# A change to a kernel

A Trainium2 kernel in Tile for eight cores. Each change is traced through the code before it is run; then its result is given, and at the end why.

## The kernel

This version passes the check below.

~~~python
import math
import numpy as np
import ml_dtypes
import concourse.bass as bass
from concourse import mybir
import concourse.libnrt as libnrt
BF = mybir.dt.bfloat16
F32 = mybir.dt.float32
U16 = mybir.dt.uint16
U32 = mybir.dt.uint32
ALU = mybir.AluOpType
ACT = mybir.ActivationFunctionType
AX = mybir.AxisListType
EN = mybir.EngineType
POOL = EN.Pool
GROUPS = [list(range(8))]
NH = 8
MW = 60 * 32
LAG = 6
ZW = 0
KINDS = "CBBCBACB"
LNEXP = "natural_log_exp_and_others"
def input_shard_spec():
    return {"x": (("core_a", "core_b", "hbm"), None, None, None)}
def _bf(a):
    return np.ascontiguousarray(a).astype(ml_dtypes.bfloat16)
def _tables():
    h = np.arange(NH, dtype=np.float64)
    gam = 1.0 - 2.0 ** (-2.0 - 5.0 * h / NH)
    jr = np.arange(4)[:, None, None, None]
    j2 = np.arange(32)[None, :, None, None]
    d1 = (np.arange(60) - 28)[None, None, :, None]
    i2 = np.arange(32)[None, None, None, :]
    dist = (np.abs(d1 - jr) + np.abs(i2 - j2)).reshape(128, MW)
    mask = gam[:, None, None] ** dist[None]
    half = 1.0 / 10000.0 ** np.linspace(0.0, 1.0, 16)
    ang = np.repeat(half, 2)
    i = np.arange(32)
    n = (i[:, None] + i[None, :]).reshape(1024)
    sin = np.sin(n[None, :] * ang[:, None])
    cos = np.cos(n[None, :] * ang[:, None])
    a1 = (gam[:, None, None] ** np.abs(i[:, None] - i[None, :])[None]).sum(-1)
    rs = (a1[:, :, None] * a1[:, None, :]).reshape(NH, 1024)
    qs = 32.0 ** -0.5 / np.sqrt(rs)
    qt = np.zeros((128, 2, 2, 1024))
    for hh in range(NH):
        p = slice(32 * (hh % 4), 32 * (hh % 4) + 32)
        qt[p, hh // 4, 0] = cos * qs[hh][None]
        qt[p, hh // 4, 1] = sin * qs[hh][None]
    kt = np.stack([np.tile(cos, (4, 1)), np.tile(sin, (4, 1))], 1)
    ident = np.eye(128)
    rot = np.zeros((128, 128))
    for m in range(64):
        rot[2 * m + 1, 2 * m] = -1.0
        rot[2 * m, 2 * m + 1] = 1.0
    blk = np.kron(np.eye(4), np.ones((32, 32)))
    cen = np.eye(128) - blk / 32.0
    caus = np.where(np.arange(128)[None, :] > np.arange(128)[:, None], -1.0e30, 0.0)
    cp = np.concatenate([ident, rot, cen, blk / 32.0, caus, np.ones((128, 128))], 1)
    g8 = np.kron(np.eye(16), np.ones((8, 8))) / 8.0
    return _bf(mask), _bf(qt), _bf(kt), _bf(cp), g8.astype(np.float32)
class _Engine:
    def __init__(self, plan, key, eng):
        self.plan, self.key, self.eng = plan, key, eng
    def __getattr__(self, name):
        fn = getattr(self.eng, name)
        if name in ("dma_start", "preload_act_table_set"):
            return fn
        def call(*a, **k):
            aps = [x for x in list(a[1:]) + [v for n, v in k.items() if n != "accum_out"] if hasattr(x, "tensor")]
            outs = [a[0]] + ([k["accum_out"]] if "accum_out" in k else [])
            self.plan.op(self.key, self.plan.cost(self.key, name, a, k, aps), outs, aps)
            return fn(*a, **k)
        return call
def _free(ap):
    n = 1
    for d in list(ap.shape)[1:]:
        n *= d
    return n
class _Plan:
    def __init__(self):
        self.clk = {e: 0.0 for e in "PADG"}
        self.wr, self.acc, self.rot = {}, {}, {}
        self.last = 0.0
    def cost(self, e, name, a, k, aps):
        n = max(_free(a[0]), max([_free(x) for x in aps if len(x.shape) > 1] + [0]) if e != "P" else 0)
        if e == "P":
            if name == "transpose":
                return 0.066
            n = _free(a[2])
            c = max(0.027, n / 1950.0)
            tp = k.get("tile_position")
            if tp is not None:
                par = 128.0 / max(a[1].shape[0] if a[1].shape[0] < 128 else a[1].shape[1], 32)
                c = c / par + 0.02
            return c
        psum = any("PSUM" in str(x.space) or "PS" == str(x.space)[-2:] for x in aps + [a[0]])
        if e == "A":
            c = 0.055 + n * 0.00083
            if any(n_ in k and hasattr(k[n_], "tensor") for n_ in ("bias", "scale")):
                c += 0.1
            return c
        if e == "G":
            return 0.04 + n * (0.002 if len(aps) > 1 else 0.001)
        two = a[0].dtype == BF or a[0].dtype == U16
        rate = 0.00104
        if two and not psum and name in ("tensor_tensor", "tensor_scalar", "tensor_copy") and all(x.dtype != F32 or _free(x) == 1 for x in aps):
            rate = 0.00052 if name == "tensor_tensor" else 0.00026
        return 0.068 + n * rate
    def op(self, e, c, outs, ins):
        t = self.clk[e]
        for x in list(outs) + list(ins):
            w = self.wr.get(x.tensor.name)
            if w is not None and x.tensor.name not in self.free:
                t = max(t, w[0] + (0.2 if w[1] != e else 0.0 if e == "P" else 0.06))
        f = t + c
        self.clk[e] = f
        for x in outs:
            self.wr[x.tensor.name] = (f, e)
        for x in list(outs) + list(ins):
            n = x.tensor.name
            self.acc[n] = max(self.acc.get(n, 0.0), f)
        self.last = max(self.last, f)
    free = ()
    def track(self, tag, bufs, tile):
        n = tile[:].tensor.name
        r = self.rot.setdefault(tag, [])
        if len(r) >= bufs:
            self.wr[n] = (self.acc.get(r[-bufs], 0.0), "X")
        r.append(n)
        return tile
    def slot(self, tag, bufs, k=0):
        r = self.rot.get(tag, [])
        return self.acc.get(r[-bufs + k], 0.0) + 0.2 if len(r) >= bufs - k and bufs > k else 0.0
    def at(self, tile):
        return self.wr.get(tile[:].tensor.name, (0.0, ""))[0] + 0.2
    def delay(self, tile, t):
        self.wr[tile[:].tensor.name] = (t, "X")
class _Stream:
    def __init__(self, gen, ok=None):
        self.gen, self.ok, self.ready, self.done = gen, ok, 0.0, False
def _run(pl, streams, until=None):
    for _ in range(5000):
        if until and until():
            return
        c = [s for s in streams if not s.done and (s.ok is None or s.ok())]
        if not c:
            return
        t = pl.clk["P"]
        s = next((s for s in c if s.ready <= t + 0.05), None) or min(c, key=lambda s: s.ready)
        pl.last = 0.0
        try:
            r = next(s.gen)
            if callable(r):
                s.ok, r = r, None
            s.ready = pl.last if r is None else r
        except StopIteration:
            s.done = True
    raise RuntimeError("no end")
def kernel(tc, ins, outs):
    nc = tc.nc
    pl = _Plan()
    te, se, ve, ge = (_Engine(pl, e, g) for e, g in zip("PADG", (nc.tensor, nc.scalar, nc.vector, nc.gpsimd)))
    out = outs[0].rearrange("b h w c -> b (h w) c")
    mask_d, qt_d, kt_d, cp_d, g8_d = _tables()
    mask_d = nc.inline_tensor(mask_d, name="c_mask")
    qt_d = nc.inline_tensor(qt_d, name="c_qt")
    kt_d = nc.inline_tensor(kt_d, name="c_kt")
    cp_d = nc.inline_tensor(cp_d, name="c_pack")
    g8_d = nc.inline_tensor(g8_d, name="c_g8")
    a2_dram = nc.dram_tensor("a2_scratch", (8, 256), BF)
    w_dram = [nc.dram_tensor("w_scratch%d" % i, (8, 512), BF) for i in range(2)]
    from contextlib import ExitStack
    with ExitStack() as st:
        cst = st.enter_context(tc.sbuf_pool(name="cst", bufs=1))
        wk = st.enter_context(tc.sbuf_pool(name="wk", bufs=2))
        sm = st.enter_context(tc.sbuf_pool(name="sm", bufs=2))
        msk_cm = ExitStack()
        msk = msk_cm.enter_context(tc.sbuf_pool(name="msk", bufs=1, side="right"))
        prb_cm = ExitStack()
        prb = prb_cm.enter_context(tc.sbuf_pool(name="prb", bufs=1, side="right"))
        pro_cm = ExitStack()
        pro = pro_cm.enter_context(tc.sbuf_pool(name="pro", bufs=1))
        sml = st.enter_context(tc.psum_pool(name="sml", bufs=2))
        ndp = st.enter_context(tc.psum_pool(name="ndp", bufs=2))
        big_cm = ExitStack()
        big = big_cm.enter_context(tc.psum_pool(name="big", bufs=2))
        st.enter_context(tc.manual_schedule(engines={EN.PE, EN.Activation, EN.DVE, EN.Pool}))
        def bigt(shape, dt=F32):
            return pl.track("big", 2, big.tile(shape, dt, name="bigt", tag="big"))
        def ndt(shape, dt=F32):
            return pl.track("ndt", 2, ndp.tile(shape, dt, name="ndt", tag="ndt"))
        def smlt(shape, dt=F32):
            return pl.track("sml", 2, sml.tile(shape, dt, name="smlt", tag="sml"))
        xd = ins["x"].rearrange("b h w c -> (b h w) c").rearrange("(t p) c -> p t c", p=128)
        x_sb = cst.tile([128, 8, 256], BF, name="x_sb")
        cp = cst.tile([128, 6, 128], BF, name="cp")
        cpd = cp_d[:].rearrange("p (a b) -> p a b", a=6)
        se.dma_start(out=cp[:, 0:2], in_=cpd[:, 0:2])
        for q in range(2):
            nc.sync.dma_start(out=x_sb[:, 4 * q:4 * q + 4], in_=xd[:, 4 * q:4 * q + 4])
        ident, rot, cen, blk, caus = (cp[:, i] for i in range(5))
        ones = cp[:, 5]
        def wload(name, eng):
            t = (cst if name == "L1_attn_Wv" else prb if name in ("L0_conv_Wo", "L1_attn_Wq", "L1_attn_Wk") else pro).tile([128, 2, 256], BF, name="ld_" + name)
            eng.dma_start(out=t[:], in_=ins[name].rearrange("(o p) i -> p o i", p=128))
            return t
        wk0 = wload("L0_conv_Wk", se)
        wq0 = wload("L0_conv_Wq", se)
        g8 = pro.tile([128, 128], F32, name="g8")
        ge.dma_start(out=g8[:], in_=g8_d[:])
        ktab = pro.tile([128, 2, 1024], BF, name="ktab")
        qtab = pro.tile([128, 2, 2, 1024], BF, name="qtab")
        mask = msk.tile([128, NH, MW], BF, name="mask")
        def tabs(t, d, c):
            nc.sync.dma_start(out=t[:, :, 512 * c:512 * c + 512], in_=d[:, :, 512 * c:512 * c + 512])
        def maskload(h):
            nc.sync.dma_start(out=mask[:, h:h + 2], in_=mask_d[h:h + 2].rearrange("h p c -> p h c"))
        tabs(ktab, kt_d, 0)
        tabs(qtab[:, 0], qt_d[:, 0], 0)
        wv0 = wload("L0_conv_Wv", se)
        se.dma_start(out=cp[:, 2:6], in_=cpd[:, 2:6])
        maskload(0)
        maskload(2)
        tabs(ktab, kt_d, 1)
        tabs(qtab[:, 1], qt_d[:, 1], 0)
        maskload(4)
        maskload(6)
        tabs(qtab[:, 0], qt_d[:, 0], 1)
        tabs(qtab[:, 1], qt_d[:, 1], 1)
        wo0 = wload("L0_conv_Wo", nc.sync)
        wq1 = wload("L1_attn_Wq", nc.sync)
        wk1 = wload("L1_attn_Wk", nc.sync)
        wv1 = wload("L1_attn_Wv", nc.sync)
        wr1 = cst.tile([128, 2, 8], BF, name="wr1")
        nc.sync.dma_start(out=wr1[:], in_=ins["L1_ffn_Wr"].rearrange("(o p) e -> p o e", p=128))
        lng = prb.tile([2, 32], BF, name="lng")
        ge.dma_start(out=lng[0:1], in_=ins["L0_conv_ln_g"].rearrange("(o p) -> o p", o=1))
        ge.dma_start(out=lng[1:2], in_=ins["L0_conv_ln_b"].rearrange("(o p) -> o p", o=1))
        br = prb.tile([128, 8], BF, name="br")
        ge.dma_start(out=br[:], in_=ins["L1_ffn_br"].rearrange("(o e) -> o e", o=1).broadcast_to([128, 8]))
        names = ["b1", "g1", "be1", "m1", "v1", "b2", "g2", "be2", "m2", "v2"]
        vec = prb.tile([16, 10, 128], BF, name="vec")
        for i, n in enumerate(names):
            ge.dma_start(out=vec[:, i], in_=ins["L1_ffn_" + n].rearrange("e (k h) -> (e k) h", k=2))
        bo = prb.tile([8, 256], BF, name="bo")
        ge.dma_start(out=bo[:], in_=ins["L1_ffn_bo"][:, :])
        W1 = cst.tile([128, 8, 2, 256], BF, name="W1")
        W2 = cst.tile([128, 8, 2, 256], BF, name="W2")
        W3 = cst.tile([128, 8, 2, 256], BF, name="W3")
        for t, n in ((W2, "W2"), (W3, "Wo"), (W1, "W1")):
            for q in range(2):
                nc.sync.dma_start(out=t[:, 4 * q:4 * q + 4], in_=ins["L1_ffn_" + n][4 * q:4 * q + 4].rearrange("e (o p) h -> p e o h", p=128))
        eps = cst.tile([128, 2], F32, name="eps")
        ve.memset(eps[:, 0:1], 1e-5)
        ve.memset(eps[:, 1:2], 1e-3)
        se.preload_act_table_set(LNEXP)
        def rsqrt(o, i, e, s=1.0):
            p = o.shape[0]
            t = sm.tile([p] + list(o.shape[1:]), F32, name="rs_t")
            se.activation(t[:], i, ACT.Ln, bias=eps[:p, e:e + 1], scale=s)
            se.activation(o, t[:], ACT.Exp, scale=-0.5)
        zer = cst.tile([128, 128], BF, name="zer")
        ve.memset(zer[:].bitcast(U32), 0)
        xT = []
        bst = sm.tile([128, 2, 2, 6], F32, name="bst")
        mv = sm.tile([128, 2, 2], F32, name="mv")
        for q in range(2):
            xt = ndt([128, 2, 512], BF)
            xT.append(xt)
            for kt in range(2):
                for t in range(4):
                    te.transpose(xt[:, kt, 128 * t:128 * t + 128], x_sb[:, 4 * q + t, 128 * kt:128 * kt + 128], ident)
            for kt in range(2):
                ve.bn_stats(bst[:, kt, q], xt[:, kt])
        wq_sb = pro.tile([128, 2, 2, 2, 128], BF, name="wq_sb")
        wk_sb = pro.tile([128, 2, 2, 2, 128], BF, name="wk_sb")
        IR = cp[:, 0:2].rearrange("p a b -> p (a b)")
        for src, dst in ((wk0, wk_sb), (wq0, wq_sb)):
            ps = bigt([128, 2, 2, 256])
            for kt in range(2):
                for o in range(2):
                    te.matmul(ps[:, kt, o], src[:, o, 128 * kt:128 * kt + 128], IR, start=True, stop=True)
            se.copy(dst[:].rearrange("p a b c d -> p (a b c d)"), ps[:].rearrange("p a b c -> p (a b c)"))
        wps = smlt([128, 512])
        def warm(n):
            for _ in range(n):
                te.matmul(wps[:], zer[:], x_sb[:, 0:2].rearrange("p a b -> p (a b)"), start=True, stop=True)
        for kt in range(2):
            ve.bn_aggr(mv[:, kt], bst[:, kt])
            ve.scalar_tensor_tensor(mv[:, kt, 1:2], mv[:, kt, 0:1], mv[:, kt, 0:1], mv[:, kt, 1:2], ALU.mult, ALU.add)
        warm(4)
        gps = smlt([128, 2, 2])
        te.matmul(gps[:].rearrange("p a b -> p (a b)"), g8[:], mv[:].rearrange("p a b -> p (a b)"), start=True, stop=True)
        warm(4)
        gv = sm.tile([128, 2], F32, name="gv")
        gst = sm.tile([128, 2, 2], F32, name="gst")
        ve.tensor_copy(gst[:], gps[:])
        for kt in range(2):
            ve.scalar_tensor_tensor(gv[:, kt:kt + 1], gst[:, kt, 0:1], gst[:, kt, 0:1], gst[:, kt, 1:2], ALU.mult, ALU.subtract)
        gr = sm.tile([128, 2], F32, name="gr")
        rsqrt(gr[:], gv[:], 0, -1.0)
        gnm = sm.tile([128, 2], F32, name="gnm")
        ve.scalar_tensor_tensor(gnm[:], gst[:, :, 0], -1.0, gr[:], ALU.mult, ALU.mult)
        xn = [[pro.tile([128, 512], BF, name="xn%d%d" % (kt, c)) for c in range(2)] for kt in range(2)]
        for c in range(2):
            se.activation(xn[0][c][:], xT[c][:, 0], ACT.Identity, bias=gnm[:, 0:1], scale=gr[:, 0:1])
            ve.tensor_scalar(xn[1][c][:], xT[c][:, 1], gr[:, 1:2], gnm[:, 1:2], ALU.mult, ALU.add)
        qp = cst.tile([128, 2, 1024], BF, name="qp")
        kp = cst.tile([128, 2, 2, 1024], BF, name="kp")
        par = cst.tile([128, 2], F32, name="par")
        for q in range(4):
            ge.memset(par[32 * q:32 * q + 32, 0:1], 1.0 - q % 2)
            ge.memset(par[32 * q:32 * q + 32, 1:2], q % 2)
        def qk_proj(dst, w, tab, hg, c, fast=False):
            cs = slice(512 * c, 512 * c + 512)
            pb, pa = smlt([128, 512]), smlt([128, 512])
            for v, ps in ((1, pb), (0, pa)):
                for kt in range(2):
                    te.matmul(ps[:], w[:, kt, hg, v], xn[kt][c][:], start=kt == 0, stop=kt == 1)
            rb = pro.tile([128, 512], BF, name="rb", bufs=2)
            se.copy(rb[:], pb[:])
            ta = pro.tile([128, 512], BF, name="ta", bufs=2)
            ve.tensor_tensor(ta[:], pa[:], tab[:, 0, cs], ALU.mult)
            (ve if fast else ge).tensor_tensor(rb[:], rb[:], tab[:, 1, cs], ALU.mult)
            if not fast:
                yield
            if dst is qp:
                ve.tensor_tensor(qp[:, hg, cs], ta[:], rb[:], ALU.add)
            else:
                ve.tensor_tensor(ta[:], ta[:], rb[:], ALU.add)
                if fast:
                    ve.tensor_scalar(kp[:, 0, hg, cs], ta[:], par[:, 0:1], None, ALU.mult)
                else:
                    se.activation(kp[:, 0, hg, cs], ta[:], ACT.Copy, scale=par[:, 0:1])
                ve.tensor_scalar(kp[:, 1, hg, cs], ta[:], par[:, 1:2], None, ALU.mult)
        v_sb = cst.tile([128, 8, 256], BF, name="v_sb")
        def v_proj(j):
            ps = smlt([128, 2, 256])
            for u in range(2):
                for kt in range(2):
                    te.matmul(ps[:, u], xn[kt][j // 2][:, 128 * (2 * (j % 2) + u):128 * (2 * (j % 2) + u) + 128], wv_sb[:, kt], start=kt == 0, stop=kt == 1)
            se.copy(v_sb[:, 2 * j:2 * j + 2].rearrange("p a b -> p (a b)"), ps[:].rearrange("p a b -> p (a b)"))
        for _ in qk_proj(kp, wk_sb, ktab, 0, 0, True):
            pass
        for _ in qk_proj(qp, wq_sb, qtab[:, 0], 0, 0, True):
            pass
        wv_sb = pro.tile([128, 2, 256], BF, name="wv_sb")
        ps = smlt([128, 2, 2, 128])
        for kt in range(2):
            for o in range(2):
                te.matmul(ps[:, kt, o], wv0[:, o, 128 * kt:128 * kt + 128], cen, start=True, stop=True)
        se.copy(wv_sb[:].rearrange("p a b -> p (a b)"), ps[:].rearrange("p a b c -> p (a b c)"))
        for j in range(2):
            v_proj(j)
        have = {("k", 0, 0), ("q", 0, 0), ("v", 0), ("v", 1)}
        def proj():
            v_proj(2)
            have.add(("v", 2))
            for kind, hg, c in (("k", 0, 1), ("v", 3, 0), ("k", 1, 0), ("q", 1, 0), ("k", 1, 1), ("q", 0, 1), ("q", 1, 1)):
                if kind == "v":
                    v_proj(3)
                    have.add(("v", 3))
                    yield from prep_a()
                else:
                    yield from qk_proj(*((kp, wk_sb, ktab) if kind == "k" else (qp, wq_sb, qtab[:, hg])), hg, c)
                    have.add((kind, hg, c))
                yield
        lgb = cst.tile([128, 2], F32, name="lgb")
        woT = cst.tile([128, 2, 256], BF, name="woT")
        wqkT = prb.tile([128, 2, 2, 256], BF, name="wqkT")
        wqk = cst.tile([128, 2, 256], BF, name="wqk")
        brf = cst.tile([128, 8], F32, name="brf")
        a1 = cst.tile([128, 16], F32, name="a1")
        c1 = cst.tile([128, 16], F32, name="c1")
        nc2 = cst.tile([128, 16], F32, name="nc2")
        cw = cst.tile([8, 256], BF, name="cw")
        a2b = prb.tile([128, 8, 256], BF, name="a2b")
        aff = prb.tile([16, 4, 128], F32, name="aff")
        tv = prb.tile([16, 4, 128], F32, name="tv")
        idf = prb.tile([16, 16], F32, name="idf")
        a2bf = prb.tile([16, 128], BF, name="a2bf")
        prepped, basics = [], []
        def prep_a():
            V = {n: vec[:, i] for i, n in enumerate(names)}
            ge.tensor_copy(idf[:], cp[:16, 0, :16])
            for l in range(2):
                s = str(l + 1)
                rsqrt(tv[:, 2 * l], V["v" + s], 1)
                ge.tensor_tensor(tv[:, 2 * l + 1], V["b" + s], V["m" + s], ALU.subtract)
                yield
            for l in range(2):
                s = str(l + 1)
                ge.tensor_tensor(aff[:, 2 * l], tv[:, 2 * l], V["g" + s], ALU.mult)
                ge.tensor_tensor(tv[:, 2 * l + 1], tv[:, 2 * l + 1], aff[:, 2 * l], ALU.mult)
                ge.tensor_tensor(aff[:, 2 * l + 1], tv[:, 2 * l + 1], V["be" + s], ALU.add)
                yield
            ge.tensor_copy(a2bf[:], aff[:, 2])
            nc.sync.dma_start(out=a2_dram[:, :].rearrange("e (k h) -> (e k) h", k=2), in_=a2bf[:])
            nc.sync.dma_start(out=a2b[:].rearrange("p a b -> p (a b)"), in_=a2_dram[:, :].rearrange("e k -> (e k)").rearrange("(o n) -> o n", o=1).broadcast_to([128, 2048]))
            pl.delay(a2b, pl.last + 5.0)
            prepped.append(1)
        def prep():
            lrep = prb.tile([2, 4, 32], BF, name="lrep")
            ve.tensor_copy(lrep[:], lng[:].unsqueeze(1).broadcast_to([2, 4, 32]))
            ps = smlt([128, 2])
            te.matmul(ps[:], lrep[:].rearrange("p a b -> p (a b)"), cp[:2, 0, 0:2], start=True, stop=True)
            ve.tensor_copy(lgb[:], ps[:])
            ve.tensor_copy(brf[:], br[:])
            ps = smlt([128, 2, 2, 128])
            for o in range(2):
                for i in range(2):
                    te.matmul(ps[:, i, o], wo0[:, o, 128 * i:128 * i + 128], ident, start=True, stop=True)
            ve.tensor_copy(woT[:].rearrange("p a b -> p (a b)"), ps[:].rearrange("p a b c -> p (a b c)"))
            yield
            for n, src in enumerate((wq1, wk1)):
                ps = smlt([128, 2, 2, 128])
                for o in range(2):
                    for i in range(2):
                        te.matmul(ps[:, i, o], src[:, o, 128 * i:128 * i + 128], ident, start=True, stop=True)
                ve.tensor_copy(wqkT[:, n].rearrange("p a b -> p (a b)"), ps[:].rearrange("p a b c -> p (a b c)"))
                yield
            ps = smlt([128, 2, 256])
            for ct in range(2):
                for ht in range(2):
                    te.matmul(ps[:, ct], wqkT[:, 0, ht, 128 * ct:128 * ct + 128], wqkT[:, 1, ht], start=ht == 0, stop=ht == 1)
            ve.tensor_scalar(wqk[:].rearrange("p a b -> p (a b)"), ps[:].rearrange("p a b -> p (a b)"), 1.0 / 16.0, None, ALU.mult)
            yield
            basics.append(1)
            ps = smlt([128, 4, 16])
            for v in range(4):
                te.transpose(ps[:, v], aff[:, v], idf[:])
            ve.tensor_copy(a1[:], ps[:, 0])
            ve.tensor_copy(c1[:], ps[:, 1])
            ve.tensor_scalar(nc2[:], ps[:, 3], -1.0, None, ALU.mult)
            yield
            c2d = prb.tile([128, 8, 17], BF, name="c2d")
            ge.memset(c2d[:], 0.0)
            for k in range(2):
                ge.tensor_scalar(c2d[:, :, 8 * k], nc2[:].rearrange("p (e k) -> p e k", k=2)[:, :, k], -1.0, None, ALU.mult)
            ps = smlt([8, 256])
            cf = c2d[:].rearrange("p a b -> p (a b)")
            for e in range(8):
                for k in range(2):
                    te.matmul(ps[:], cf[:, 8 * (2 * e + k):8 * (2 * e + k) + 8], W3[:, e, k], start=(e == 0 and k == 0), stop=(e == 7 and k == 1))
                if e % 2:
                    yield
            ve.tensor_tensor(cw[:], ps[:], bo[:], ALU.add)
            yield
        GT = [None] * 4
        pl.free = {kp[:].tensor.name, qp[:].tensor.name, v_sb[:].tensor.name}
        units = [(iq, hg, jt) for iq in range(4) for hg in range(2) for jt in range(8)]
        nun = len(units)
        ret_at = [0]
        def ret_ok():
            if ret_at[0] >= nun:
                return True
            iq, hg, jt = units[ret_at[0]]
            return {("k", hg, jt // 4), ("q", hg, iq // 2), ("v", jt // 2)} <= have
        def retention():
            pas, nd, todo, mult, absq = {}, {}, [], [], []
            def tail(iq, hg):
                ndx = nd.pop((iq, hg))
                num, den = ndx[:, 0], ndx[:, 1]
                if hg == 0:
                    GT[iq] = wk.tile([128, 2, 256], BF, name="gt", bufs=3), []
                gt, ready = GT[iq]
                nb = gt[:, hg]
                se.copy(nb, num)
                dc = wk.tile([128, 256], BF, name="dc", bufs=1)
                ve.tensor_scalar(dc[:], den, 1.0, 50000.0, ALU.max, ALU.min)
                yield
                sq = wk.tile([128, 2, 256], BF, name="sq", bufs=1)
                ve.tensor_tensor(sq[:, 0], nb, nb, ALU.mult)
                ve.scalar_tensor_tensor(sq[:, 1], dc[:], 1.0e-5, dc[:], ALU.mult, ALU.mult)
                yield
                vps = smlt([128, 256])
                te.matmul(vps[:], blk, sq[:, 0], start=True, stop=False)
                te.matmul(vps[:], blk, sq[:, 1], start=False, stop=True)
                lt = wk.tile([128, 256], BF, name="lt", bufs=1)
                lf = wk.tile([128, 256], F32, name="lf", bufs=1)
                se.activation(lf[:], vps[:], ACT.Ln)
                se.activation(lt[:], lf[:], ACT.Exp, scale=-0.5)
                yield
                ve.tensor_tensor(nb, nb, lt[:], ALU.mult)
                yield
                if hg:
                    pl.clk["A"] += 2.6
                    se.activation(gt[:], gt[:], ACT.Gelu, bias=lgb[:, 1:2], scale=lgb[:, 0:1])
                    se.preload_act_table_set(LNEXP)
                    ready.append(1)
            def step_tail():
                while todo:
                    try:
                        next(todo[0])
                        return
                    except StopIteration:
                        todo.pop(0)
            for idx in range(nun + LAG):
                old = idx - LAG
                if idx < nun:
                    iq, hg, jt = units[idx]
                    S = bigt([128, 4, 256])
                    for h in (0, 2, 1, 3):
                        r = 64 * (h // 2)
                        te.matmul(S[:, h], kp[r:r + 64, h % 2, hg, 128 * jt:128 * jt + 128], qp[r:r + 64, hg, 256 * iq:256 * iq + 256], start=True, stop=True, tile_position=(r, 0))
                if old >= 0:
                    oiq, ohg, ojt = units[old]
                    if ojt == 0:
                        nd[oiq, ohg] = ndt([128, 2, 256])
                        te.matmul(nd[oiq, ohg][:].rearrange("p a b -> p (a b)"), zer[:], qp[:, 0, 0:512], start=True, stop=False)
                    ndx = nd[oiq, ohg]
                    P, A = pas.pop(old)
                    for h in range(4):
                        hh = 4 * ohg + h
                        te.matmul(ndx[32 * h:32 * h + 32, 0], v_sb[:, ojt, 32 * hh:32 * hh + 32], P[:, h], start=False, stop=False, tile_position=(0, 32 * h))
                    for h in range(4):
                        te.matmul(ndx[32 * h:32 * h + 32, 1], ones[:, 0:32], A[:, h], start=False, stop=ojt == 7, tile_position=(0, 32 * h))
                gate = 0.0
                new = []
                if idx < nun:
                    gate = pl.slot("big", 2)
                    o = (8 * iq - 4 * jt + 28) * 32
                    P = pl.track("P", LAG + 2, msk.tile([128, 4, 256], BF, name="P", bufs=LAG + 2))
                    M = mask[:, 4 * hg:4 * hg + 4, o:o + 256]
                    ca, cd, cg = (pl.clk[e] for e in "ADG")
                    if cg <= ca + 0.9:
                        kind = "C"
                    elif cd + 0.8 < ca:
                        kind = "A"
                    else:
                        kind = "B"
                    if kind == "A":
                        ve.tensor_tensor(P[:], S[:], M, ALU.mult)
                    else:
                        Sb = pl.track("Sb", 4, msk.tile([128, 4, 256], BF, name="Sb", bufs=4))
                        se.copy(Sb[:], S[:])
                        if kind == "C":
                            ge.tensor_tensor(P[:], Sb[:], M, ALU.mult)
                        else:
                            new.append((P, Sb, M))
                    pas[idx] = [P, None]
                    absq.append((idx, idx + (4 if kind == "C" else 3 if kind == "A" else 2)))
                for P, Sb, M in mult:
                    ve.tensor_tensor(P[:], Sb[:], M, ALU.mult)
                mult = new
                for ent in [e for e in absq if e[1] <= idx]:
                    absq.remove(ent)
                    A = pl.track("A", LAG, msk.tile([128, 4, 256], BF, name="A", bufs=LAG))
                    P = pas[ent[0]][0]
                    pas[ent[0]][1] = A
                    ve.tensor_scalar(A[:].rearrange("p a b -> p (a b)").bitcast(U16), P[:].rearrange("p a b -> p (a b)").bitcast(U16), 0x7FFF, None, ALU.bitwise_and)
                if old >= 0 and ojt == 7:
                    todo.append(tail(oiq, ohg))
                step_tail()
                nx = idx + 1 - LAG
                if 0 <= nx < nun:
                    gate = max(gate, pl.at(pas[nx][1]) - 0.3)
                ret_at[0] = idx + 1
                yield gate
            while todo:
                step_tail()
                yield
        yT = cst.tile([128, 2, 1024], BF, name="yT")
        v1 = cst.tile([128, 8, 256], BF, name="v1")
        def layernorm(src, yb, x):
            bs = sm.tile([128, 2, 6], F32, name="ln_bs" + x, bufs=1)
            m = sm.tile([128, 2, 2], F32, name="ln_mv" + x, bufs=1)
            for t in range(2):
                ve.bn_stats(bs[:, t], src[:, t])
            for t in range(2):
                ve.bn_aggr(m[:, t], bs[:, t])
            yield
            r = sm.tile([128, 2], F32, name="ln_r" + x, bufs=1)
            l = sm.tile([128, 2], F32, name="ln_l" + x, bufs=1)
            se.activation(l[:], m[:, :, 1], ACT.Ln, bias=eps[:, 0:1])
            se.activation(r[:], l[:], ACT.Exp, scale=-0.5)
            yield
            for t in range(2):
                ve.tensor_scalar(yb[:, t], src[:, t], m[:, t, 0:1], r[:, t:t + 1], ALU.subtract, ALU.mult)
        T2 = [None, None]
        Y2 = [None, None]
        WB = [None, None]
        WT = [None, None]
        def transposed(src, dst):
            ps = smlt([128, 2, 256], BF)
            for t in range(2):
                for k in range(2):
                    te.transpose(ps[:, k, 128 * t:128 * t + 128], src[:, t, 128 * k:128 * k + 128], ident)
            se.copy(dst, ps[:])
        yv = [0]
        chained = [0]
        def chain(iq):
            ih, x = iq // 2, str(iq % 2)
            q2 = slice(2 * (iq % 2), 2 * (iq % 2) + 2)
            gt = GT[iq][0]
            if iq % 2 == 0:
                T2[ih] = ch.tile([128, 4, 256], F32, name="t2", bufs=2)
                Y2[ih] = ch.tile([128, 2, 512], BF, name="y2T", bufs=2)
            t2, y2T = T2[ih][:, q2], Y2[ih]
            t1 = ch.tile([128, 2, 256], F32, name="t1" + x)
            ps = smlt([128, 2, 256])
            for t in range(2):
                for k in range(2):
                    te.matmul(ps[:, t], gt[:, k, 128 * t:128 * t + 128], woT[:, k], start=k == 0, stop=k == 1)
            ve.tensor_tensor(t1[:], ps[:], x_sb[:, 2 * iq:2 * iq + 2], ALU.add)
            yield
            y = ch.tile([128, 2, 256], BF, name="y" + x)
            yield from layernorm(t1, y, x)
            yield
            transposed(y, yT[:, :, 256 * iq:256 * iq + 256])
            yield
            G = ch.tile([128, 2, 256], BF, name="G" + x)
            ps = smlt([128, 2, 256])
            for m in range(2):
                for k in range(2):
                    te.matmul(ps[:, m], wqk[:, k, 128 * m:128 * m + 128], yT[:, k, 256 * iq:256 * iq + 256], start=k == 0, stop=k == 1)
            se.copy(G[:], ps[:])
            ps = smlt([128, 2, 256])
            for u in range(2):
                t = 2 * iq + u
                for k in range(2):
                    te.matmul(ps[:, u], yT[:, k, 128 * t:128 * t + 128], wv1[:, k], start=k == 0, stop=k == 1)
            se.copy(v1[:, 2 * iq:2 * iq + 2], ps[:])
            while yv[0] < iq:
                yield lambda: yv[0] >= iq
            yv[0] = iq + 1
            yield
            pes, pTs, ris = {}, {}, {}
            def scores(t):
                n = 128 * (2 * iq + t + 1)
                cs = [(c, min(512, n - c)) for c in range(0, n, 512)]
                pss = []
                mx = sm.tile([128, 2], F32, name="mx" + x)
                for ci, (c, w) in enumerate(cs):
                    ps = smlt([128, 512])
                    pss.append(ps)
                    last = c + w == n
                    for k in range(2):
                        te.matmul(ps[:, :w], G[:, k, 128 * t:128 * t + 128], yT[:, k, c:c + w], start=k == 0, stop=(k == 1 and not last))
                    if last:
                        te.matmul(ps[:, w - 128:w], ident, caus, start=False, stop=True)
                    ve.tensor_reduce(mx[:, ci:ci + 1], ps[:, :w], AX.X, ALU.max, negate=True)
                if len(cs) > 1:
                    ve.tensor_tensor(mx[:, 0:1], mx[:, 0:1], mx[:, 1:2], ALU.min)
                pe = ch.tile([128, 1024], BF, name="pe" + x)
                rsum = sm.tile([128, 2], F32, name="rsum" + x)
                for ci, (c, w) in enumerate(cs):
                    se.activation(pe[:, c:c + w], pss[ci][:, :w], ACT.Exp, bias=mx[:, 0:1], accum_out=rsum[:, ci:ci + 1])
                if len(cs) > 1:
                    ve.tensor_tensor(rsum[:, 0:1], rsum[:, 0:1], rsum[:, 1:2], ALU.add)
                ri = sm.tile([128, 1], F32, name="ri" + x)
                ve.reciprocal(ri[:], rsum[:, 0:1])
                pes[t], ris[t] = pe, ri
            def turn(t):
                n = 2 * iq + t + 1
                pt = smlt([128, 8, 128], BF)
                for s in range(n):
                    te.transpose(pt[:, s], pes[t][:, 128 * s:128 * s + 128], ident)
                pTs[t] = ch.tile([128, 8, 128], BF, name="pT" + x)
                (se.copy if ih else ve.tensor_copy)(pTs[t][:, :n], pt[:, :n])
            def weigh(t):
                n = 2 * iq + t + 1
                po = smlt([128, 256])
                for s in range(n):
                    te.matmul(po[:], pTs[t][:, s], v1[:, s], start=s == 0, stop=s == n - 1)
                ve.scalar_tensor_tensor(t2[:, t], po[:], ris[t][:], t1[:, t], ALU.mult, ALU.add)
            scores(0)
            yield
            turn(0)
            yield
            scores(1)
            weigh(0)
            yield
            turn(1)
            yield
            weigh(1)
            yield
            y2 = ch.tile([128, 2, 256], BF, name="y" + x)
            yield from layernorm(t2, y2, x)
            yield
            transposed(y2, y2T[:, :, 256 * (iq % 2):256 * (iq % 2) + 256])
            chained[0] = iq + 1
            yield
        def router(ih):
            ps = smlt([128, 4, 8])
            for t in range(4):
                for k in range(2):
                    te.matmul(ps[:, t], Y2[ih][:, k, 128 * t:128 * t + 128], wr1[:, k], start=k == 0, stop=k == 1)
            lg = sm.tile([128, 32], F32, name="lg")
            ve.tensor_scalar(lg[:], ps[:].rearrange("p a b -> p (a b)"), 0.125, None, ALU.mult)
            la = cst.tile([128, 8, 32], F32, name="la%d" % ih)
            with tc.collective(replica_groups=GROUPS, shared_outs=[la[:]], sems=1) as cc:
                inc = cc.remote_dma_broadcast_einops(la[:], lg[:], remote_sem=cc.sems[0], repeat="R p f -> S p R f")
                cc.wait_inc(cc.sems[0], inc, acquire=[la[:]])
            pl.delay(la, pl.last + 4.0)
            yield pl.last + 4.0
            ls = sm.tile([128, 4, 8], F32, name="ls")
            ve.tensor_reduce(ls[:].rearrange("p a b -> p (a b)"), la[:].rearrange("p r f -> p f r"), AX.X, ALU.add)
            ve.tensor_tensor(ls[:], ls[:], brf[:].unsqueeze(1).broadcast_to([128, 4, 8]), ALU.add)
            m4 = sm.tile([128, 4], F32, name="m4")
            ve.tensor_reduce(m4[:], ls[:], AX.X, ALU.max)
            ve.tensor_tensor(ls[:], ls[:], m4[:].unsqueeze(2).broadcast_to([128, 4, 8]), ALU.subtract)
            se.activation(ls[:], ls[:], ACT.Exp)
            yield
            ve.tensor_reduce(m4[:], ls[:], AX.X, ALU.add)
            ve.reciprocal(m4[:], m4[:])
            wb = sm.tile([128, 4, 8], BF, name="wb")
            ve.tensor_tensor(wb[:], ls[:], m4[:].unsqueeze(2).broadcast_to([128, 4, 8]), ALU.mult)
            yield
            ps = smlt([8, 512], BF)
            for t in range(4):
                te.transpose(ps[:, 128 * t:128 * t + 128], wb[:, t], ident)
            wT = sm.tile([8, 512], BF, name="wT")
            WT[ih] = wT
            ve.tensor_copy(wT[:], ps[:])
            nc.sync.dma_start(out=w_dram[ih][:, :], in_=wT[:])
            wbc = ch.tile([128, 8, 512], BF, name="wbc", bufs=1)
            WB[ih] = wbc
            pl.delay(wbc, pl.last + 5.5)
            nc.sync.dma_start(out=wbc[:].rearrange("p a b -> p (a b)"), in_=w_dram[ih][:, :].rearrange("e t -> (e t)").rearrange("(o n) -> o n", o=1).broadcast_to([128, 4096]))
            yield
        def send(ob, o0, nt):
            evp = ev[:, :, o0 % 4:o0 % 4 + nt]
            with tc.collective(replica_groups=GROUPS, shared_outs=[evp], sems=1, stream="gather", alternate_barrier_sems=True) as cc:
                total = 0
                for arm in tc.SwitchCoreId([POOL]):
                    r = arm.logical % 8
                    if r:
                        dst = libnrt.logical_to_physical_core_id(arm.logical - r, arm.node_id_4)
                        d = libnrt.PhysicalAddress.from_phys(dst)
                        m = libnrt.get_dma_mask_from_physical(arm.pa.phys, dst)
                        if arm < 8:
                            total += bin(m).count("1")
                        cc.remote_dma(evp[:, r], ob, remote_sem=cc.sems[0], pid=d.pnc, routing_id=d.rid, dma_engine_mask=m)
                    else:
                        cc.wait_entry_barrier(synchronizes=[evp])
                for arm in tc.SwitchCoreId([POOL]):
                    if arm.logical % 8 == 0:
                        cc.wait_inc(cc.sems[0], total, acquire=[evp])
            for r in range(8):
                (nc.sync if r % 2 else se).dma_start(out=out[r, 128 * o0:128 * (o0 + nt)].rearrange("(t p) c -> p t c", p=128), in_=evp[:, r] if r else ob)
        H1 = {}
        late = [None, None]
        folded = [0]
        fpool = [None]
        def fold():
            for e in range(8):
                for k in range(2):
                    ge.tensor_tensor(W2[:, e, k], W2[:, e, k], a2b[:, e], ALU.mult)
                    folded[0] += 1
                    yield pl.clk["P"] + 0.7
        def fpt(shape):
            if fpool[0] is None:
                return smlt(shape)
            return pl.track("fpt", 4, fpool[0].tile(shape, F32, name="fpt", tag="fpt"))
        def fgate(k=0):
            return pl.slot("sml", 2, k) if fpool[0] is None else pl.slot("fpt", 4, k)
        def ffn(ih, lead, nb):
            h2 = late[ih].tile([128, 8, 2, 512], BF, name="h2")
            for i in range(8 + lead):
                if i < 8:
                    e = i
                    H1[e] = pl.track("h1%d" % ih, nb, late[ih].tile([128, 2, 512], BF, name="h1", bufs=nb))
                    for m in range(2):
                        ps = fpt([128, 512])
                        for k in range(2):
                            te.matmul(ps[:], W1[:, e, k, 128 * m:128 * m + 128], Y2[ih][:, k], start=k == 0, stop=k == 1)
                        c = 2 * e + m
                        se.activation(H1[e][:, m], ps[:], ACT.Relu, bias=c1[:, c:c + 1], scale=a1[:, c:c + 1])
                        yield fgate()
                if i < lead:
                    continue
                e = i - lead
                yield lambda: WB[ih] is not None
                yield max(fgate(), pl.at(H1[e]), pl.at(WB[ih]) - 0.5)
                while folded[0] < 2 * e + 2:
                    next(folding.gen)
                for m in range(2):
                    ps = fpt([128, 512])
                    for k in range(2):
                        te.matmul(ps[:], W2[:, e, k, 128 * m:128 * m + 128], H1[e][:, k], start=k == 0, stop=k == 1)
                    c = 2 * e + m
                    ve.scalar_tensor_tensor(h2[:, e, m], ps[:], nc2[:, c:c + 1], WB[ih][:, e], ALU.max, ALU.mult)
                    yield fgate()
            yield lambda: len(late) == 3
            ob = late[2].tile([128, 4, 256], BF, name="ob", bufs=2)
            for t in range(4):
                ps = fpt([128, 256])
                for e in range(8):
                    for k in range(2):
                        te.matmul(ps[:], h2[:, e, k, 128 * t:128 * t + 128], W3[:, e, k], start=(e == 0 and k == 0), stop=False)
                    if e == 3:
                        yield pl.clk["P"]
                te.matmul(ps[:], WT[ih][:, 128 * t:128 * t + 128], cw[:], start=False, stop=True)
                ve.tensor_tensor(ob[:, t], ps[:], T2[ih][:, t], ALU.add)
                yield fgate()
                if ih and t % 2:
                    send(ob[:, t - 1:t + 1], 4 * ih + t - 1, 2)
            if not ih:
                send(ob[:], 0, 4)
        def seq(*fs):
            for f in fs:
                yield from f
        def lazy(f, i):
            yield from f(i)
        ret = _Stream(retention(), ret_ok)
        pro_s = _Stream(proj())
        prep_s = _Stream(prep())
        folding = _Stream(fold(), lambda: prep_s.done)
        _run(pl, [pro_s, ret], lambda: pro_s.done)
        pro_cm.close()
        ch = st.enter_context(tc.sbuf_pool(name="ch", bufs=1, reuse_waits="tile"))
        def chains(iq):
            yield lambda: basics and GT[iq] is not None and GT[iq][1] and chained[0] >= iq - 1
            yield pl.clk["A"]
            yield from chain(iq)
        cs = [_Stream(chains(iq)) for iq in range(4)]
        rs = [_Stream(router(ih), lambda ih=ih: chained[0] >= 2 * ih + 2) for ih in range(2)]
        f0 = _Stream(ffn(0, 3, 4), lambda: chained[0] >= 2)
        _run(pl, [prep_s, folding] + cs + [ret], lambda: prep_s.done and folding.done)
        prb_cm.close()
        late[0] = st.enter_context(tc.sbuf_pool(name="late0", bufs=1, reuse_waits="tile"))
        _run(pl, rs[:1] + cs + [ret, f0], lambda: ret.done)
        msk_cm.close()
        big_cm.close()
        lt_ = st.enter_context(tc.sbuf_pool(name="late1", bufs=1, side="right", reuse_waits="tile"))
        late[1] = lt_
        late.append(lt_)
        ev = lt_.tile([128, 8, 4, 256], BF, name="ev")
        fpool[0] = st.enter_context(tc.psum_pool(name="fp", bufs=4, reuse_waits="tile"))
        ge.memset(ev[:].rearrange("p a b c -> p (a b c)").bitcast(U32), 0)
        f1 = _Stream(ffn(1, 8, 8), lambda: chained[0] >= 4 and f0.done)
        _run(pl, rs + cs + [f0, f1])
~~~

## The check

Each version is built for the chip and then run in the instruction-level simulator with its race detector on. The run must end, and the outputs must be finite and agree with the reference within bounds. A version can fail by a data race, a semaphore race, a deadlock, NaN or inf, wrong values, a read of memory that it has not written, or a refusal by the build. The simulator fills memory that was never written with NaN and refuses most reads of bytes that still belong to an earlier tile. Tile gives a tile its slot at its first write; tiles of one tag take their slots in the order in which the code first writes them, while other ready work may be reordered; a deadlock over slots is found when the kernel is built.

## Change 1, to the kernel above

~~~diff
--- before.py
+++ after.py
@@ -224,6 +224,12 @@
         maskload(2)
         tabs(ktab, kt_d, 1)
         tabs(qtab[:, 1], qt_d[:, 1], 0)
+        names = ["b1", "g1", "be1", "m1", "v1", "b2", "g2", "be2", "m2", "v2"]
+        vec = prb.tile([16, 10, 128], BF, name="vec")
+        for i, n in enumerate(names):
+            nc.sync.dma_start(out=vec[:, i], in_=ins["L1_ffn_" + n].rearrange("e (k h) -> (e k) h", k=2))
+        bo = prb.tile([8, 256], BF, name="bo")
+        nc.sync.dma_start(out=bo[:], in_=ins["L1_ffn_bo"][:, :])
         maskload(4)
         maskload(6)
         tabs(qtab[:, 0], qt_d[:, 0], 1)
@@ -239,12 +245,6 @@
         ge.dma_start(out=lng[1:2], in_=ins["L0_conv_ln_b"].rearrange("(o p) -> o p", o=1))
         br = prb.tile([128, 8], BF, name="br")
         ge.dma_start(out=br[:], in_=ins["L1_ffn_br"].rearrange("(o e) -> o e", o=1).broadcast_to([128, 8]))
-        names = ["b1", "g1", "be1", "m1", "v1", "b2", "g2", "be2", "m2", "v2"]
-        vec = prb.tile([16, 10, 128], BF, name="vec")
-        for i, n in enumerate(names):
-            ge.dma_start(out=vec[:, i], in_=ins["L1_ffn_" + n].rearrange("e (k h) -> (e k) h", k=2))
-        bo = prb.tile([8, 256], BF, name="bo")
-        ge.dma_start(out=bo[:], in_=ins["L1_ffn_bo"][:, :])
         W1 = cst.tile([128, 8, 2, 256], BF, name="W1")
         W2 = cst.tile([128, 8, 2, 256], BF, name="W2")
         W3 = cst.tile([128, 8, 2, 256], BF, name="W3")
@@ -361,10 +361,11 @@
                 if kind == "v":
                     v_proj(3)
                     have.add(("v", 3))
-                    yield from prep_a()
                 else:
                     yield from qk_proj(*((kp, wk_sb, ktab) if kind == "k" else (qp, wq_sb, qtab[:, hg])), hg, c)
                     have.add((kind, hg, c))
+                    if (kind, hg, c) == ("k", 1, 1):
+                        yield from prep_a()
                 yield
         lgb = cst.tile([128, 2], F32, name="lgb")
         woT = cst.tile([128, 2, 256], BF, name="woT")
@@ -435,9 +436,9 @@
             ve.tensor_scalar(nc2[:], ps[:, 3], -1.0, None, ALU.mult)
             yield
             c2d = prb.tile([128, 8, 17], BF, name="c2d")
-            ge.memset(c2d[:], 0.0)
+            ve.memset(c2d[:], 0.0)
             for k in range(2):
-                ge.tensor_scalar(c2d[:, :, 8 * k], nc2[:].rearrange("p (e k) -> p e k", k=2)[:, :, k], -1.0, None, ALU.mult)
+                ve.tensor_scalar(c2d[:, :, 8 * k], nc2[:].rearrange("p (e k) -> p e k", k=2)[:, :, k], -1.0, None, ALU.mult)
             ps = smlt([8, 256])
             cf = c2d[:].rearrange("p a b -> p (a b)")
             for e in range(8):
~~~

### Trace

1. The diff, in order.
   - Hunk 1: the `names` list, `vec` [16,10,128] and `bo` [8,256] (both pool `prb`) are now created before `maskload(4)`. Their 11 DMAs go from `nc.sync` instead of `ge`.
   - Hunk 2: the old copies of those lines go.
   - Hunk 3: `yield from prep_a()` moves from the `"v"` branch to just after `("k", 1, 1)`.
   - Hunk 4: the zeroing of `c2d` [128,8,17] and its two strided writes move from `ge` to `ve`.

2. Names. Does any reader of `names`, `vec` or `bo` run before the new definitions? Readers are `prep_a` (`V = {n: vec[:, i] ...}`) and `prep` (`ve.tensor_tensor(cw[:], ps[:], bo[:], ALU.add)`). Both are generators started by `_run` near the end, and `prb` is entered well above hunk 1. All names are bound in time.

3. Legality of the new DMAs. The Trainium skill's DMA page says a casting DMA belongs to GpSimd only, so a float32 source into BF tiles would be refused on `nc.sync`. Is the source bf16? The inputs come from `setup_float32`, yet the passing code loads `ins["x"]`, `L1_ffn_Wr` and `L1_ffn_W1` into BF tiles from `nc.sync`, which could not cast. Those inputs therefore arrive as bf16. The dtype of `L1_ffn_b1` and its nine companions, and of `bo`, is not printed; nothing shows them treated differently. The unseen part is a residual risk.

4. Shapes. Each source `"e (k h) -> (e k) h"` is [16,128], matching `vec[:, i]`; i=0, 5 and 9 write separate 256-byte runs per partition. `bo` is [8,256] on both sides. The runs are contiguous and no transpose or accumulation is requested. Descriptor counts are tiny.

5. Queue waits. Could an earlier SP transfer hold `vec` behind compute that needs `vec`? Earlier ones are x, `ktab`, `qtab` and mask loads into fresh tiles, none waiting on compute. `rsqrt` on ScalarE waits only for these loads. `prb` keeps the same tiles in another creation order, each a separate tag with one slot, so its total is unchanged. No cycle forms.

6. Order in `proj`. The loop gives k(0,1), v3, k(1,0), q(1,0), k(1,1), then `prep_a`, then q(0,1), q(1,1). `prep_a` still finishes before `pro_s.done`, which is the condition ending the first `_run`. `prep_s` starts only in the second `_run`, so its first read `te.transpose(ps[:, v], aff[:, v], idf[:])` comes after the writers of `aff` and `idf` in trace order. `a2_dram` and `a2b` are likewise written before `fold` reads `a2b`, since `folding` demands `prep_s.done`.

7. Does the delay starve retention? `ret_ok` for unit 8 (iq 0, hg 1, jt 0) needs k(1,0), q(1,0) and v0, all before `prep_a`; unit 12 needs k(1,1), added to `have` before `prep_a` starts. Unit 32 (iq 2) needs q(0,1), which comes later. When `ret_ok` is false, `_run` still has `pro_s`, so progress continues.

8. Activation tables. `prep_a` issues Ln and Exp between retention steps. The Gelu in `tail` and its `se.preload_act_table_set(LNEXP)` sit with no yield between them, so `prep_a` cannot land between.

9. The clocks shift, so kinds A, B and C may be chosen differently. A kind C unit at 10 gets its `A` tile at 14, kind B at 12, kind A at 13, and all are popped at 16. With `LAG + 2` = 8 slots for P and 6 for `A`, every choice has its absolute value emitted before the pop. B's multiplication is emitted at idx+1, before its absolute value at idx+2.

10. `c2d` on VectorE. The memset covers 136 BF elements per partition; the writes at columns 0 and 8 are [128,8] from F32 SBUF `nc2`, an ordinary converting `tensor_scalar` with one tensor input. For e=0,k=0 the flat position is 0, slice 0:8, column 0; e=3,k=1 is 59, slice 56:64, column 3; e=7,k=1 is 127, slice 120:128, column 7. Memset, `nc2` and the writes are now on one engine; the skill's VectorE page warns that program order alone does not secure a read after write, but Tile tracks these accesses and puts in the semaphores. The matmul's reads are tracked as well. `_Plan.cost` on key `D` handles both calls without a missing attribute.

11. Lifetimes. `c2d`, `vec` and `bo` are last read in `prep`, and `prb_cm.close()` follows `prep_s.done and folding.done`. `vec` is never overwritten while `prep_a` reads it.

12. Nothing followed above reaches a failure. The riskiest new access is the SP load into `vec`; step 5 closes its ordering, while its source dtype rests on the bf16 loads beside it. A pass is expected.

Verdict before the run: it passes the check (chance of passing: 86 in 100).

### Result

The version read memory that it had not written, or went out of bounds.

~~~text
concourse.bass_interp.WorkerFailure: Worker process crashed during simulation: 1 (exit code 1), 2 (exit code 1), 3 (exit code 1), 4 (exit code 1), 5 (exit code 1), 6 (exit code 1), 7 (exit code 1), 8 (exit code 1)
Worker 1 raised RuntimeError: Attempt to read data for sbuf tensor lgb_322 (id: 51) accessed memory that's uninitialized
(The other workers' errors are in this exception's `raised`, and on stderr.)
~~~

## Trying a fix

Worker 1 reports a read of uninitialized SBUF tensor `lgb_322` (id 51). `lgb` is written only in the first step of `prep`, which runs after `pro_s.done`; its reader is the Gelu in `tail`. For `tail(0, 1)` that is the fifth resume: appended at idx 15+6=21, reached at idx 25. Hunk 3 puts the waits of `prep_a` after `("k", 1, 1)`, when `ret_ok` caps retention only at unit 32, no longer at 8. So retention likely emits idx 25 before `proj` ends, and the reader precedes the writer in program order. The repair must fix that order regardless of the estimated clocks. Writing `lgb` just before the moved `prep_a`, with no yield after `have.add`, does so: unit 12 cannot pass earlier. No other `prep` product is read by retention.

~~~diff
--- before.py
+++ after.py
@@ -366,4 +366,9 @@
                     have.add((kind, hg, c))
                     if (kind, hg, c) == ("k", 1, 1):
+                        lrep = prb.tile([2, 4, 32], BF, name="lrep")
+                        ve.tensor_copy(lrep[:], lng[:].unsqueeze(1).broadcast_to([2, 4, 32]))
+                        ps = smlt([128, 2])
+                        te.matmul(ps[:], lrep[:].rearrange("p a b -> p (a b)"), cp[:2, 0, 0:2], start=True, stop=True)
+                        ve.tensor_copy(lgb[:], ps[:])
                         yield from prep_a()
                 yield
@@ -403,9 +408,4 @@
             prepped.append(1)
         def prep():
-            lrep = prb.tile([2, 4, 32], BF, name="lrep")
-            ve.tensor_copy(lrep[:], lng[:].unsqueeze(1).broadcast_to([2, 4, 32]))
-            ps = smlt([128, 2])
-            te.matmul(ps[:], lrep[:].rearrange("p a b -> p (a b)"), cp[:2, 0, 0:2], start=True, stop=True)
-            ve.tensor_copy(lgb[:], ps[:])
             ve.tensor_copy(brf[:], br[:])
             ps = smlt([128, 2, 2, 128])
~~~

The Gelu at idx 25 now always follows the `lgb` copy, since that copy is emitted before unit 12 is allowed. `lrep` stays in `prb`, so the space total is unchanged, and its `sml` slot is released by the copy. The remaining risk is retention running further ahead: the fourth `gt` tile, first written at idx 61, reuses a slot that `chain(0)` must have read. The cap at unit 32 leaves a wide margin, so a pass is likely. Chance of passing: 87 in 100.

The patched version passed the check.

The run confirms that `lgb` had no earlier writer in traced order; it was not on a chip. The patch cures the fault: unit 12 needs k(1,1), and the copy precedes it. It keeps the whole change, but TensorE's queue now meets the `lng` wait inside `proj`. Before the `proj` loop would also do. "The cap at unit 32" holds only until q(0,1); the next cap, unit 40, until q(1,1).

## Why change 1 failed

The rule comes from the code: a tile's writer must be traced before its reader, and between two interleaved generators only something that the code enforces guarantees that: a readiness predicate, a run's end condition, or one generator that drives the other, as `ffn` does with `next(folding.gen)`. `ret_ok` checks k, q and v and no product of `prep`.

Before the change `proj` suspended 5 times after k(1,1); with `prep_a` there it suspends 9 times. Nothing but planned times, which are not printed, kept retention short of the Gelu.

On a chip the result would be wrong too: the Gelu would use whatever bytes lay in the tile (not run there).

The trace in hindsight. Step 7 went wrong. It asked "Does the delay starve retention?" and answered from `ret_ok` and units 8, 12 and 32, but never asked what retention reads when it runs ahead. It assumed k, q and v were its only inputs.

Step 8 had the Gelu in `tail` in hand and looked only at the table set, not at its bias and scale. Step 6 stated that `prep_s` starts in the second `_run`, then checked only `aff`, `idf`, `a2_dram` and `a2b`.

In the passing kernel no line guarded the order. `prep_a` stood before k(1,0), while unit 8 was held back, so `proj` finished soon enough and `prep_s`, first in the next `_run` list, came in time.

Step 12 therefore named the wrong riskiest access. The slot and index numbers in steps 9 and 10 recount correctly. Steps 5 and 11 each hold a harmless slip: `rsqrt` also reads `eps`, which a memset writes, and `vec` is last read in `prep_a`, not in `prep`.

To carry over. When work moves inside one of several interleaved generators, list every tile the other generators read, and check that something the code enforces, such as a readiness predicate or a run's end condition, and not the planner's timing, puts its writer first in traced order.
